# A change to a kernel

A Trainium2 kernel in raw Bass. Each change is traced through the code before it is run; then its result is given, and at the end why.

## The inputs

From the reference program:

~~~python
kernel_name = 'mk_decoder_preln_d1_seqx_r8_5c9738'
~~~

The reference program's inputs, by name, type and shape:

~~~text
x: float32 [4, 512, 128]
ctx_1024: float32 [4, 77, 128]
L0_attn_Wu: float32 [256, 128]
L0_attn_bu: float32 [256]
L0_attn_Wv: float32 [256, 128]
L0_attn_bv: float32 [256]
L0_attn_Wo: float32 [128, 256]
L0_attn_bo: float32 [128]
L0_attn_zero: float32 [8, 1]
L0_attn_pos: float32 [8, 255]
L0_xattn_Wq: float32 [128, 16, 64]
L0_xattn_Wk: float32 [128, 16, 64]
L0_xattn_Wv: float32 [128, 16, 64]
L0_xattn_Wo: float32 [16, 64, 128]
L0_xattn_proj: float32 [128, 64]
L0_ffn_router_w: float32 [8, 128]
L0_ffn_w_gate: float32 [8, 256, 128]
L0_ffn_w_up: float32 [8, 256, 128]
L0_ffn_w_down: float32 [8, 128, 256]
~~~

## The kernel

This version passes the check below. Parts that the changes do not touch are left out, as marked.

~~~python
import concourse.bass as bass
from concourse import mybir
from contextlib import ExitStack
F32 = mybir.dt.float32
F32R = mybir.dt.float32r
BF16 = mybir.dt.bfloat16
I32 = mybir.dt.int32
U32 = mybir.dt.uint32
ALU = mybir.AluOpType
ACT = mybir.ActivationFunctionType
AX = mybir.AxisListType
P = 128
NB = 4
POS = 512
TPB = POS // P
TILES = NB * TPB
D1 = 256
MH, MHD = 8, 32
CTX = 77
H, DH, M = 16, 64, 128
HA = P + 2
G = 4
NG = H // G
UNITS = H // 2
LAG = 3
E, HID = 8, 256
TOKENS = NB * POS
TOPK = 2
CAP = TOKENS
ROW = P + 2
PAD_ROW = E * CAP
BLOCKS = 40
RUN = TOPK * TOKENS // P + E - 1
RING = 8
XRING = 16
WRING = 8
AHEAD = 4
EARLY = 2 * RING
LATE = BLOCKS - EARLY
EBITS = 3
LN_EPS = 1e-5
RMS_EPS = 1e-8
RELU_EPS = 1e-3
RATIO = float(M) ** -0.5
NO_DEST = TOPK * TOKENS
def decoder_kernel(nc, x, ctxT, wuv, bu, bv, woaT, bo, coef, wk, wv, wq, wo, projT, router, wgu, wd,
                   out, xs, ys):
    with ExitStack() as ctx:
        def sb(name, shape, dt=F32, stack=ctx):
            return stack.enter_context(nc.sbuf_tensor(name, shape, dt))
        def sem(name):
            return ctx.enter_context(nc.semaphore(name))
        X = sb("X", [P, TILES, P])
# ... lines 54 to 63 left out
        ident = sb("ident", [P, P])
# ... lines 65 to 73 left out
        before = sb("before", [P, P], BF16)
# ... lines 75 to 80 left out
        base = sb("base", [P, E])
        table = sb("table", [1, BLOCKS], I32)
        word_of = sb("word_of", [1, BLOCKS // RING], I32)
        shifts = sb("shifts", [1, BLOCKS // RING, RING])
        with ExitStack() as first:
            def sa(name, shape, dt=F32):
                return sb(name, shape, dt, first)
            wuv_sb = sa("wuv_sb", [P, 2 * D1])
            projT_sb = sa("projT_sb", [P, 2 * M])
# ... lines 90 to 113 left out
        V_EPS, RSTD, STD, RMS, INV, SCALE, ONE_RSTD, NEG_SHIFT, SHIFT = range(9)
# ... lines 115 to 139 left out
        wgu_sb = sb("wgu_sb", [P, WRING, 2 * HID])
        xb = sb("xb", [P, XRING, ROW])
        xT = sb("xT", [P, 2, P])
        silu_g = sb("silu_g", [P, 2, HID])
        hid = sb("hid", [P, 2, HID])
        yo = sb("yo", [P, XRING, P])
        with ExitStack() as second:
            def sc(name, shape, dt=F32):
                return sb(name, shape, dt, second)
            relu_z = sc("relu_z", [P, 2, POS])
            q = sc("q", [P, 4, POS])
            rden = sc("rden", [P, 2, TPB])
        y_back = sb("y_back", [P, NB, TOPK, POS])
        bank = [ctx.enter_context(nc.psum_tensor(f"bank{i}", [P, POS], F32)) for i in range(2)]
        num = ctx.enter_context(nc.psum_tensor("num", [P, TPB, POS], F32))
        bank += [num[:, i, :] for i in range(4)]
        bank += [ctx.enter_context(nc.psum_tensor(f"bank{i}", [P, POS], F32)) for i in (6, 7)]
        bank = [b if i in (2, 3, 4, 5) else b[:, :] for i, b in enumerate(bank)]
        uv_bank, kv_bank, ks_bank, o_bank, t_bank = bank[0:2], bank[2:4], bank[4:6], bank[6], bank[7]
        fold_bank = uv_bank + ks_bank
        z_bank = bank[0:2]
# ... lines 161 to 186 left out
        z_full, relu_done, q_done = map(sem, ("z_full", "relu_done", "q_done"))
        num_done, rden_done, att_done = sem("num_done"), sem("rden_done"), sem("att_done")
        tb_full = sem("tb_full")
        ln3_stats, ln3_moments, ln3_step, y3_done, y3T_done, y3_twice = map(
# ... lines 191 to 193 left out
        dest_done, sent = sem("dest_done"), sem("sent")
        table_step = sem("table_step")
        ld_xb = [sem(f"ld_xb{j}") for j in range(XRING)]
        tx_full, xT_done = sem("tx_full"), sem("xT_done")
        gu_full, silu_done, hid_done = sem("gu_full"), sem("silu_done"), sem("hid_done")
        dn_full, yo_done = sem("dn_full"), sem("yo_done")
        y_sent = [sem(f"y_sent{j}") for j in range(XRING)]
        ld_y = [sem(f"ld_y{n}") for n in range(NB)]
        add_step = sem("add_step")
        stored = sem("stored")
        block = ctx.enter_context(nc.Block())
        def t_job(kind, n):
            order = [("xn", 0)]
            for m in range(1, NB):
                order += [("xn", m), ("y2", m - 1)]
            order += [("y2", NB - 1)]
            return order.index((kind, n))
        def split_matmul(ps, a_hi, a_lo, b_hi, b_lo, start=True, stop=True):
            nc.tensor.matmul(ps, a_hi, b_hi, start=start, stop=False)
            nc.tensor.matmul(ps, a_hi, b_lo, start=False, stop=False)
            return nc.tensor.matmul(ps, a_lo, b_hi, start=False, stop=stop)
        def batch(t, n):
            return t[:, n, :] if isinstance(n, int) else t[:, bass.ds(n, 1), :].rearrange("p a c -> p (a c)")
        def tile_of(n, t):
            return X[:, TPB * n + t, :] if isinstance(n, int) else \
                X[:, bass.ds(n * TPB + t, 1), :].rearrange("p a c -> p (a c)")
        xs_blocks = xs.rearrange("(a p) c -> p a c", p=P)
        x_view = x.rearrange("n (t p) d -> n p t d", p=P)
        out_view = out.rearrange("n (t p) d -> n p t d", p=P)
        ys_view = ys.rearrange("(n p a) d -> n p (a d)", n=NB, p=P)
        FILL_ROWS = xs_blocks.shape[1]
        CONSTS = 18 + RING
        WARM = 6
        FIRST = 3
        PE_MIXER, PE_Y2, ACT_Y2, DVE_Y2, POOL_LN2 = 2, 6, 6, 3, 2
        POOL_NORM = 3
        SCATTER = (10, 11, 12, 13)
        DVE_NORM = 0
        DVE_ROUTE = (3, 3, 3, 3, 3, 4, 4, 4)
        DVE_TABLE = 5
        ACT_Y3 = 5
        ACT_SECOND = 8
        PE_Y3, PE_LOGITS, PE_RANKS = 5, 6, 8
        ROUTE_STEPS = 21
        TAKEN_STEP, DIFF_STEP = 11, 13
        NEVER_ZERO = -1e-30
        FILLS = 3 * 16
        ROWS_EARLY, WORDS_EARLY, USED, ROWS_LATE, WORDS_LATE = 11, 14, 19, 32, 35
        LN1_STEPS = 10
        gu_bank, tx_bank, dn_bank = bank[0:2], bank[2:4], bank[4:6]
        def wait_past(eng, semaphore, value):
            if not isinstance(value, int) or value > 0:
                eng.wait_ge(semaphore, value)
        def over_batches(eng, body, end):
            body(0, None)
            for n in range(1, NB):
                body(n, n - 1)
            end()
        def wait_alone(eng, semaphore, value):
            eng.wait_ge(semaphore, value)
            if not isinstance(value, int):
                eng.sem_inc(waits_passed, 1)
        def pipeline(eng, stages, window=None, beside=None, late=None, moved=()):
            depth = max(lag for lag, _ in stages)
            def tick(i, j):
                for lag, fn in stages:
                    s = i * RING + (j - lag)
                    if 0 <= s < RUN and (fn, s) not in moved:
                        fn(s, (j - lag) % RING, i + (j - lag) // RING, *((j - lag,) if window else ()))
            for i in range(BLOCKS // RING):
                if late and i == EARLY // RING:
                    late()
                if window:
                    window(i)
                for j in range(RING):
                    tick(i, j)
                    for step in (beside or {}).get(i * RING + j, ()):
                        step()
            if window:
                window(BLOCKS // RING)
            for j in range(depth):
                tick(BLOCKS // RING, j)
        @block.sync
        def _(sp):
            for g in range(NG):
                part = slice(G // 2 * g, G // 2 * (g + 1))
                sp.dma_start(wk_sb[:, part, :], wk[:, part, :]).then_inc(ld_wk[g], 16)
# ... lines 281 to 306 left out
            def read_rows(first, last):
                for s in range(first, last):
                    rows_at[s] = sp.value_load(table[0:1, s:s + 1]).with_bounds(min_val=0, max_val=PAD_ROW)
            def load_rows(s):
                if s >= XRING:
                    sp.wait_ge(y_sent[s % XRING], s // XRING * 16)
                sp.dma_start(xb[:, s % XRING, :], xs[bass.ds(rows_at[s], P), :]).then_inc(ld_xb[s % XRING], 16)
            def load_weights(s):
                if s >= WRING:
                    sp.wait_ge(gu_full, s - WRING + 1)
                at = (rows_at[s] & ((E - 1) * CAP)).with_bounds(min_val=0, max_val=(E - 1) * CAP)
                sp.dma_start(wgu_sb[:, s % WRING, :], wgu_rows[bass.ds(at, CAP), :].rearrange("(p a) c -> p (a c)", p=P)
                             ).then_inc(ld_wgu[s % WRING], 16)
            sp.wait_ge(table_step, ROWS_EARLY)
            read_rows(0, AHEAD)
            for s in range(FIRST):
# ... lines 323 to 331 left out
            for s in range(WRING, EARLY):
# ... lines 333 to 335 left out
                load_weights(s)
            sp.wait_ge(table_step, ROWS_LATE)
            read_rows(EARLY, EARLY + XRING)
            for s in range(EARLY, EARLY + 2):
                load_weights(s)
# ... lines 341 to 343 left out
            for s in range(EARLY + 2, RUN):
                if s >= EARLY + XRING:
                    read_rows(s, s + 1)
                load_weights(s)
                load_rows(s)
            for j in (*range(RUN % XRING, XRING), *range(RUN % XRING)):
                sp.wait_ge(y_sent[j], len(range(j, RUN, XRING)) * 16)
            for n in range(NB):
                sp.dma_start(y_back[:, n, :, :].rearrange("p k c -> p (k c)"), ys_view[n, :, :]).then_inc(ld_y[n], 16)
# ... lines 353 to 357 left out
        def _(pool):
            g = nc.gpsimd
            made = []
            def const(ins):
                ins.then_inc(consts, 1)
                made.append(ins)
            const(g.memset(ident[:, :], 0.0))
            const(g.memset(p_mhalf[:, :], -0.5))
            const(g.memset(p_half[:, :], 0.5))
# ... lines 367 to 373 left out
            const(g.iota(iota_e[:, :], [[1, E]], base=0, channel_multiplier=0, allow_small_or_imprecise_dtypes=True))
            pool.wait_ge(consts, 11)
            const(g.affine_select(out=ident[:, :], in_=ident[:, :], compare_op=ALU.not_equal, fill=1.0,
                                  base=0, pattern=[[-1, P]], channel_multiplier=1))
            const(g.memset(vw[:, :, :, P:P + 1], 1.0))
# ... lines 379 to 381 left out
            const(g.affine_select(out=before[:, :], in_=before[:, :], compare_op=ALU.is_gt, fill=0.0,
                                  base=0, pattern=[[1, P]], channel_multiplier=-1))
            for j in range(RING):
                const(g.memset(shifts[:, :, j:j + 1], float(1 << EBITS * j)))
            const(g.iota(cap_e[:, :], [[CAP, E]], base=0, channel_multiplier=0, allow_small_or_imprecise_dtypes=True))
# ... lines 387 to 392 left out
            def ln1_chain(tiles, before):
# ... lines 394 to 407 left out
                for i, step in enumerate(steps):
                    pool.wait_ge(ln1_step, before + i)
                    step().then_inc(ln1_step, 1)
            def scales(n):
                pool.wait_ge(moments_done, TPB * (n + 1))
                ln1_chain(slice(TPB * n, TPB * (n + 1)), LN1_STEPS * n + 2)
            scales(0)
            def ln_rstd(var_ap, step_sem, count):
                g.tensor_scalar(var_eps[:, :], var_ap, LN_EPS, None, ALU.add).then_inc(step_sem, 1)
                pool.wait_ge(step_sem, count + 1)
                g.tensor_tensor(rstd[:, :], var_eps[:, :], p_mhalf[:, 0:TPB], ALU.pow).then_inc(step_sem, 1)
            def ln2(n):
                pool.wait_ge(ln2_moments, TPB * (n + 1))
                ln_rstd(moments_b[:, :, 1], ln2_step, 2 * n)
            def shortcut(n):
                pool.wait_ge(ln1_step, LN1_STEPS * (n + 1) + 2)
                pool.wait_ge(xn_done, TPB * (n + 1))
                for i in range(TPB * n, TPB * (n + 1)):
                    g.tensor_scalar(X[:, i, :], X[:, i, :], ln1[:, ONE_RSTD, i:i + 1], ln1[:, SHIFT, i:i + 1],
                                    ALU.mult, ALU.add).then_inc(shortcut_done, 1)
                if n == 0:
                    pool.wait_ge(ld_biaso, 16)
                pool.wait_ge(shortcut_done, TPB * (n + 1))
                g.tensor_tensor(X[:, TPB * n:TPB * (n + 1), :], X[:, TPB * n:TPB * (n + 1), :],
                                bias_o[:, :].unsqueeze(1).broadcast_to([P, TPB, P]), ALU.add).then_inc(biased, 1)
            for n in range(NB):
# ... lines 434 to 438 left out
                if n + 2 < NB:
                    scales(n + 2)
            pool.wait_ge(filled, FILLS)
            def third_norm(m):
                wait_alone(pool, ln3_moments, m * TPB + TPB)
                g.tensor_scalar(var_eps[:, :], moments_b[:, :, 1], LN_EPS, None, ALU.add).then_inc(ln3_step, 1)
                if not isinstance(m, int) or m > 0:
                    wait_alone(pool, sent, m * 16 * TOPK * TPB)
                pool.wait_ge(ln3_step, m * 2 + 1)
                g.tensor_tensor(rstd[:, :], var_eps[:, :], p_mhalf[:, 0:TPB], ALU.pow).then_inc(ln3_step, 1)
                g.tensor_copy(rows[:, :, :, P].bitcast(I32),
                              batch4(dest, m).rearrange("p a k t -> p (a k) t")).then_inc(dest_done, 1)
            def batch4(t, m):
                return t[:, m:m + 1, :, :] if isinstance(m, int) else t[:, bass.ds(m, 1), :, :]
            def scatter(m, t):
                if t == 0:
                    pool.wait_ge(dest_done, m + 1)
                    pool.sem_inc(waits_passed, 1)
                    wait_alone(pool, y3_twice, m + 1)
                    wait_alone(pool, route, m * ROUTE_STEPS + ROUTE_STEPS + 1)
                for k in range(TOPK):
                    g.indirect_dma_start(
                        out=xs, out_offset=bass.IndirectOffsetOnAxis(ap=slot_i[:, t, k:k + 1], axis=0),
                        in_=rows[:, k, t, :], in_offset=None).then_inc(sent, 16)
            def attention(n, m):
                for k in range(H):
                    if m is None and k == POOL_LN2:
                        ln2(NB - 1)
                    if m is not None and k == POOL_NORM:
                        third_norm(m)
                    for t in range(TPB):
                        if m is not None and k == SCATTER[t]:
                            scatter(m, t)
            def last_routing():
                third_norm(NB - 1)
            over_batches(pool, attention, last_routing)
            def send(s, j, turn):
                wait_alone(pool, yo_done, s + 1)
                g.indirect_dma_start(
                    out=ys, out_offset=bass.IndirectOffsetOnAxis(ap=xb[:, s % XRING, P:P + 1].bitcast(I32), axis=0),
                    in_=yo[:, s % XRING, :], in_offset=None, bounds_check=NO_DEST - 1, oob_is_err=False).then_inc(y_sent[s % XRING], 16)
            pipeline(pool, [(2, send)], beside={5: [lambda t=t: scatter(NB - 1, t) for t in range(TPB)]})
        @block.scalar
        def _(act):
            a = nc.scalar
            act.dma_start(projT_sb[0:DH, 0:M], projT).then_inc(ld_proj, 16)
            act.dma_start(projT_sb[DH:P, M:2 * M], projT).then_inc(ld_proj, 16)
            act.dma_start(X[:, 0:TPB, :], x_view[0, :, :, :]).then_inc(ld_x[0], 16)
            act.dma_start(ctxT_sb[:, :], ctxT).then_inc(ld_ctx, 16)
            a.preload_act_table(ACT.Silu)
            def copy(dst, src, **kw):
                return a.activation(dst, src, ACT.Copy, **kw)
            for g in range(NG):
                act.wait_ge(wk_full, g + 1)
                copy(key_hi[:, POS * g:POS * (g + 1)], fold_bank[g], scale=RATIO).then_inc(wk_hi_done, 1)
            act.wait_ge(ld_ctx, 16)
            copy(ctxT_hi[:, :], ctxT_sb[:, :]).then_inc(ctx_hi_done, 1)
            for g in range(NG):
                act.wait_ge(wvo_full, g + 1)
                copy(wvo_hi[:, POS * g:POS * (g + 1)], fold_bank[g]).then_inc(wvo_hi_done, 1)
            act.wait_ge(consts, CONSTS)
            def y2T_high(n):
                act.wait_ge(t_full, t_job("y2", n) + 1)
                copy(y2T_hi[:, n, :], t_bank).then_inc(y2T_hi_done, 1)
            def wq_high(g):
                act.wait_ge(wq_full, g + 1)
                copy(feat_hi[:, POS * g:POS * (g + 1)], uv_bank[0], scale=RATIO).then_inc(wq_hi_done, 1)
            for n in range(NB):
                def values(i):
                    f = NG * n + i
                    act.wait_ge(vw_full, f + 1)
                    if f >= 2:
                        act.wait_ge(ks_full, 2 * (f - 1))
                    copy(vw[:, i % 2, :, 0:P], kv_bank[1][0:CTX, :].rearrange("p (h d) -> p h d", h=G)).then_inc(vw_done, 1)
                def keep_kvw(u):
                    act.wait_ge(ks_full, UNITS * n + u + 1)
                    copy(kvw_sb[:, n, 2 * HA * u:2 * HA * (u + 1)], ks_bank[u % 2][:, 0:2 * HA]).then_inc(ks_free, 1)
                values(0)
                act.wait_ge(t_full, t_job("xn", n) + 1)
                if n:
                    act.wait_ge(uv_full, 4 * n)
                copy(xnT[:, :], t_bank).then_inc(t_free, 1)
                values(1)
                if n == 0:
                    act.wait_ge(ld_bias, 16 * 2)
                for i in range(4):
                    act.wait_ge(uv_full, 4 * n + i + 1)
                    if n and i == 2:
                        act.wait_ge(o_prod, n)
                    dst, bias = (v_hist[:, n, i, :], bias_v) if i < 2 else (u_sb[:, i - 2, :], bias_u)
                    a.activation(dst, uv_bank[i % 2], ACT.Silu, bias=bias[:, i % 2:i % 2 + 1]).then_inc(uv_evac, 1)
                keep_kvw(0)
# ... lines 531 to 538 left out
                keep_kvw(6)
                keep_kvw(7)
                if n:
                    y2T_high(n - 1)
            act.wait_ge(ks_free, UNITS * NB)
            act.wait_ge(wq_lo_done, NG)
            def turned_rows(m):
                act.wait_ge(tb_full, m + 1)
                copy(y3T[:, :], t_bank).then_inc(y3T_done, 1)
            def second_rows(m):
                act.wait_ge(y3_done, m * TPB + TPB)
                copy(rows[:, 1, :, 0:P], rows[:, 0, :, 0:P]).then_inc(y3_twice, 1)
            def second_silu(m):
                act.wait_ge(route, m * ROUTE_STEPS + DIFF_STEP + 1)
                a.activation(l_silu[:, :], l_diff[:, :], ACT.Silu).then_inc(silu_w_done, 1)
            def attention(n, m):
                for k in range(H):
                    f = n * H + k
                    act.wait_ge(z_full, f + 1)
                    wait_past(act, q_done, f - 1)
                    a.activation(relu_z[:, k % 2, :], z_bank[k % 2], ACT.Relu).then_inc(relu_done, 1)
                    wait_past(act, num_done, (f - 3) * TPB)
                    act.wait_ge(relu_done, f + 1)
                    if f == 0:
                        act.wait_ge(o_prod, NB)
                    copy(q[:, k % 4, :], relu_z[:, k % 2, :], bias=RELU_EPS).then_inc(q_done, 1)
                    if m is None and k == ACT_Y2:
                        y2T_high(NB - 1)
                    if m is not None and k == ACT_Y3:
                        turned_rows(m)
                        second_rows(m)
                    if m is not None and k == ACT_SECOND:
                        second_silu(m)
            over_batches(act, attention, lambda: None)
            def keep_x(s, j, turn):
                act.wait_ge(tx_full, s + 1)
                copy(xT[:, j % 2, :], tx_bank[j % 2][:, 0:P]).then_inc(xT_done, 1)
            def gate(s, j, turn):
                act.wait_ge(gu_full, s + 1)
                a.activation(silu_g[:, j % 2, :], gu_bank[j % 2][:, 0:HID], ACT.Silu).then_inc(silu_done, 1)
            def weigh(s, j, turn):
                act.wait_ge(dn_full, s + 1)
                a.activation(yo[:, s % XRING, :], dn_bank[j % 2][:, 0:P], ACT.Copy,
                             scale=xb[:, s % XRING, P + 1:P + 2]).then_inc(yo_done, 1)
            pipeline(act, [(0, keep_x), (1, gate), (2, weigh)], beside={
                2: [lambda: turned_rows(NB - 1)],
                3: [lambda: second_rows(NB - 1)],
                4: [lambda: second_silu(NB - 1)]})
        @block.vector
        def _(dve):
            v = nc.vector
            def lo(dst, src, hi, scale=1.0, op=ALU.mult):
                return v.scalar_tensor_tensor(dst, src, scale, hi, op, ALU.subtract)
            def first_moments(n):
                dve.wait_ge(ld_x[n], 16)
                for t in range(TPB * n, TPB * (n + 1)):
                    v.bn_stats(stats[:, t, :], X[:, t, :]).then_inc(stats_done, 1)
                dve.wait_ge(stats_done, TPB * (n + 1))
                for t in range(TPB * n, TPB * (n + 1)):
                    v.bn_aggr(moments[:, t, :], stats[:, t, :]).then_inc(moments_done, 1)
            def wk_low(g):
                dve.wait_ge(wk_hi_done, g + 1)
                part = slice(POS * g, POS * (g + 1))
                lo(key_lo[:, part], fold_bank[g], key_hi[:, part], RATIO).then_inc(wk_lo_done, 1)
            def wvo_low(g):
                dve.wait_ge(wvo_hi_done, g + 1)
                part = slice(POS * g, POS * (g + 1))
                lo(wvo_lo[:, part], fold_bank[g], wvo_hi[:, part]).then_inc(wvo_lo_done, 1)
            v.memset(warm[:, :], 1.0).then_inc(warm_set, 1)
            v.memset(projT_sb[0:DH, M:2 * M], 0.0).then_inc(apart, 1)
            v.memset(projT_sb[DH:P, 0:M], 0.0).then_inc(apart, 1)
            v.memset(wo_sb[0:DH, :, P:2 * P], 0.0).then_inc(apart, 1)
            v.memset(wo_sb[DH:P, :, 0:P], 0.0).then_inc(apart, 1)
# ... lines 612 to 618 left out
            def first_norm(n):
                dve.wait_ge(ln1_step, LN1_STEPS * (n + 1) + 2)
                if n:
                    dve.wait_ge(t_full, t_job("xn", n - 1) + 1)
                for t in range(TPB * n, TPB * (n + 1)):
                    v.tensor_scalar(xn[:, t % TPB, :], X[:, t, :], moments[:, t, 0:1], ln1[:, SCALE, t:t + 1],
                                    ALU.subtract, ALU.mult).then_inc(xn_done, 1)
            first_norm(0)
            steps = [0]
            def conv(ins):
                steps[0] += 1
                ins.then_inc(conv_step, 1)
            def residual(n):
                dve.wait_ge(o_full, n + 1)
                dve.wait_ge(biased, n + 1)
                part = X[:, TPB * n:TPB * (n + 1), :].rearrange("p t c -> p (t c)")
                v.tensor_tensor(part, part, o_bank, ALU.add).then_inc(o_free, 1)
                dve.wait_ge(o_free, n + 1)
                for t in range(TPB):
                    v.bn_stats(stats[:, t, :], X[:, TPB * n + t, :]).then_inc(ln2_stats, 1)
                dve.wait_ge(ln2_stats, TPB * (n + 1))
                for t in range(TPB):
                    v.bn_aggr(moments_b[:, t, :], stats[:, t, :]).then_inc(ln2_moments, 1)
            def second_norm(n):
                dve.wait_ge(ln2_step, 2 * (n + 1))
                for t in range(TPB):
                    v.tensor_scalar(y2[:, t, :], X[:, TPB * n + t, :], moments_b[:, t, 0:1], rstd[:, t:t + 1],
                                    ALU.subtract, ALU.mult).then_inc(y2_done, 1)
            def y2T_low(n):
                dve.wait_ge(y2T_hi_done, n + 1)
                lo(y2T_lo[:, n, :], t_bank, y2T_hi[:, n, :]).then_inc(t_free, 1)
            def wq_low(g):
                dve.wait_ge(wq_hi_done, g + 1)
                part = slice(POS * g, POS * (g + 1))
                lo(feat_lo[:, part], uv_bank[0], feat_hi[:, part], RATIO).then_inc(wq_lo_done, 1)
            def keys(n, i):
                f = NG * n + i
                dve.wait_ge(kp_full, f + 1)
                if f >= 2:
                    dve.wait_ge(ks_full, 2 * (f - 1))
                v.tensor_scalar(kp[:, i % 2, :], kv_bank[0][0:CTX, :], 0.0, RELU_EPS, ALU.max, ALU.add).then_inc(kp_done, 1)
# ... lines 660 to 662 left out
            for n in range(NB):
                def convolve(m):
                    for j in range(2):
                        if m == n:
                            conv(v.tensor_scalar(acc[:, n % 2, j, :], v_hist[:, 0, j, :], coef_sb[:, j, m:m + 1], None, ALU.mult))
                        else:
                            dve.wait_ge(conv_step, steps[0] - 1)
                            conv(v.scalar_tensor_tensor(acc[:, n % 2, j, :], v_hist[:, n - m, j, :], coef_sb[:, j, m:m + 1],
                                                        acc[:, n % 2, j, :], ALU.mult, ALU.add))
# ... lines 672 to 706 left out
            def over(ap, dim, shape):
                return ap.unsqueeze(dim).broadcast_to(shape)
            logits = o_bank[:, 0:TPB * E].rearrange("p (t e) -> p t e", e=E)
            rank = o_bank[:, 64:64 + TPB * E].rearrange("p (t e) -> p t e", e=E)
            total = o_bank[:, 128:128 + E]
            tcount = [0]
            def table_steps(first, count, start, stop):
                for make, wait in blocks_table(first, count)[start:stop]:
                    if wait and tcount[0]:
                        dve.wait_ge(table_step, tcount[0])
                    tcount[0] += 1
                    make().then_inc(table_step, 1)
            o = slice(0, 1)
            def blocks_table(first, count):
                steps = []
                def tstep(make, wait=True):
                    steps.append((make, wait))
# ... lines 724 to 726 left out
                index = seq[o, 0:count]
                tstep(lambda: v.scalar_tensor_tensor(t_cnt[o, :], base[o, :], 0.0 if early else float(P - 1), cap_e[o, :],
                                                     ALU.add, ALU.subtract))
                tstep(lambda: v.tensor_scalar(t_cnt[o, :], t_cnt[o, :], 7, None, ALU.arith_shift_right))
                tstep(lambda: v.tensor_copy(t_nb[o, :], t_cnt[o, :]))
                if not early:
                    tstep(lambda: v.tensor_tensor(t_nb[o, :], t_nb[o, :], t_used[o, 0:E], ALU.add))
                tstep(lambda: v.tensor_tensor(t_prod[o, :, :], tri[o, :, :], t_nb[o, :].unsqueeze(1).broadcast_to([1, E, E]), ALU.mult))
                tstep(lambda: v.tensor_scalar(t_jump[o, :], t_nb[o, :], -float(P), float(CAP), ALU.mult, ALU.add), False)
                if not early:
                    tstep(lambda: v.scalar_tensor_tensor(t_jump[o, :], t_skip[o, :], float(P), t_jump[o, :], ALU.mult, ALU.add))
                tstep(lambda: v.tensor_reduce(t_end[o, :], t_prod[o, :, :], AX.X, ALU.add))
# ... lines 739 to 743 left out
                if early:
                    tstep(lambda: v.tensor_scalar(table[o, 0:count], t_sum[o, 1, 0:count], float(PAD_ROW), None, ALU.min))
                else:
                    tstep(lambda: v.tensor_scalar(table[o, first:first + count], t_sum[o, 1, 0:count], t_first[o, 0:1],
                                                  float(PAD_ROW), ALU.add, ALU.min))
                assert len(steps) == (ROWS_EARLY if early else ROWS_LATE - USED)
                words = slice(first // RING, (first + count) // RING)
                tstep(lambda: v.scalar_tensor_tensor(t_sum[o, 0, 0:count], t_sum[o, 0, 0:count], float(E - 1),
                                                     shifts[o, 0:count // RING, :].rearrange("p a b -> p (a b)"),
# ... lines 753 to 765 left out
            def weighted_sum(n, h):
                f = n * H + h
                dve.wait_ge(num_done, f * TPB + TPB)
                banks = num[:, 2 * (h % 2):2 * (h % 2) + 2, 0:2 * HA].rearrange("p b (t c) -> p b t c", t=2)
                v.reciprocal(rden[:, h % 2, :].rearrange("p (b t) -> p b t", t=2), banks[:, :, :, P]).then_inc(rden_done, 1)
                wait_past(dve, att_done, f * TPB)
                dve.wait_ge(rden_done, f + 1)
                for t in range(TPB):
                    v.scalar_tensor_tensor(tile_of(n, t), banks[:, t // 2, t % 2, 0:P], rden[:, h % 2, t:t + 1], tile_of(n, t),
                                           ALU.mult, ALU.add).then_inc(att_done, 1)
            def third_moments(m):
                wait_alone(dve, att_done, m * H * TPB + H * TPB)
                for t in range(TPB):
                    v.bn_stats(stats[:, t, :], tile_of(m, t)).then_inc(ln3_stats, 1)
                wait_alone(dve, ln3_stats, m * TPB + TPB)
                for t in range(TPB):
                    v.bn_aggr(moments_b[:, t, :], stats[:, t, :]).then_inc(ln3_moments, 1)
            def third_norm(m):
                dve.wait_ge(ln3_step, m * 2 + 2)
                for t in range(TPB):
                    v.tensor_scalar(rows[:, 0, t, 0:P], tile_of(m, t), moments_b[:, t, 0:1], rstd[:, t:t + 1],
                                    ALU.subtract, ALU.mult).then_inc(y3_done, 1)
            def routing(m):
                count = [0]
                def step(make, wait=True):
                    if wait:
                        wait_alone(dve, route, m * ROUTE_STEPS + count[0] + 1)
                    count[0] += 1
                    make().then_inc(route, 1)
                kk, ke, e3 = [P, TPB, TOPK], [P, TPB, TOPK, E], [P, TPB, E]
                def top():
                    dve.wait_ge(logits_full, m + 1)
                    for t in range(TPB):
                        step(lambda: v.max(top_v[:, t, :], logits[:, t, :]), False)
                def top_index():
                    for t in range(TPB):
                        step(lambda: v.max_index(top_i[:, t, :], top_v[:, t, :], logits[:, t, :]), t == 0)
                def choose():
                    step(lambda: v.tensor_copy(top_f[:, :, :], top_i[:, :, 0:TOPK]))
                    step(lambda: v.tensor_tensor(chosen[:, :, :, :], over(top_f[:, :, :], 3, ke),
                                                 iota_e[:, :].unsqueeze(1).unsqueeze(1).broadcast_to(ke), ALU.is_equal))
                def take():
                    step(lambda: v.tensor_tensor(taken[:, :, :], chosen[:, :, 0, :], chosen[:, :, 1, :], ALU.add))
                def difference():
                    step(lambda: v.tensor_tensor(l_diff[:, :], top_v[:, :, 1], top_v[:, :, 0], ALU.subtract), False)
                    step(lambda: v.tensor_scalar(l_diff[:, :], l_diff[:, :], NEVER_ZERO, None, ALU.min))
                def slots():
                    dve.wait_ge(rank_full, m + 1)
                    step(lambda: v.tensor_tensor(slot_e[:, :, :], rank, over(base[:, :], 1, e3), ALU.add), False)
                    step(lambda: v.tensor_tensor(slot_k[:, :, :, :], chosen[:, :, :, :], over(slot_e[:, :, :], 2, ke), ALU.mult))
                def places():
                    step(lambda: v.tensor_reduce(slot_f[:, :, :], slot_k[:, :, :, :], AX.X, ALU.add))
                    step(lambda: v.tensor_tensor(base[:, :], base[:, :], total, ALU.add), False)
                    step(lambda: v.tensor_copy(slot_i[:, :, :], slot_f[:, :, :]))
                def weights():
                    weight = rows[:, :, :, P + 1]
                    step(lambda: v.reciprocal(l_inv[:, :], l_diff[:, :]), False)
                    dve.wait_ge(silu_w_done, m + 1)
                    step(lambda: v.tensor_tensor(weight[:, 1, :], l_silu[:, :], l_inv[:, :], ALU.mult))
                    step(lambda: v.tensor_scalar(weight[:, 0, :], weight[:, 1, :], -1.0, 1.0, ALU.mult, ALU.add))
                    assert count[0] == ROUTE_STEPS, count[0]
# ... lines 827 to 848 left out
            def last_routing():
                third_moments(NB - 1)
            over_batches(dve, attention, last_routing)
            def hidden(s, j, turn):
                dve.wait_ge(silu_done, s + 1)
                v.tensor_tensor(hid[:, j % 2, :], gu_bank[j % 2][:, HID:2 * HID], silu_g[:, j % 2, :], ALU.mult).then_inc(hid_done, 1)
# ... lines 855 to 864 left out
            for n in range(NB):
                dve.wait_ge(ld_y[n], 16)
                part = X[:, TPB * n:TPB * (n + 1), :].rearrange("p t c -> p (t c)")
                for k in range(TOPK):
                    v.tensor_tensor(part, part, y_back[:, n, k, :], ALU.add).then_inc(add_step, 1)
                    if k == 0:
                        dve.wait_ge(add_step, 2 * n + 1)
        @block.tensor
        def _(pe):
            def transposes(dst, srcs):
                for i, src in enumerate(srcs):
                    last = nc.tensor.transpose(dst[:, P * i:P * (i + 1)], src, ident[:, :])
                return last
            pe.wait_ge(warm_set, 1)
            for i in range(WARM):
                nc.tensor.matmul(t_bank, warm[:, 0:P], warm[:, :], start=True, stop=True)
            def project(ps, w, g):
                for i in range(G // 2):
                    last = nc.tensor.matmul(ps[:, 2 * M * i:2 * M * (i + 1)], w[:, G // 2 * g + i, :], projT_sb[:, :],
                                            start=True, stop=True)
                return last
            pe.wait_ge(ld_proj, 32)
            pe.wait_ge(apart, 2)
# ... lines 888 to 891 left out
            for g in range(NG):
                pe.wait_ge(ld_wvo[g // 2], 48)
                pe.wait_ge(wk_lo_done, g + 1)
                for i in range(G // 2):
                    last = nc.tensor.matmul(fold_bank[g][:, 2 * P * i:2 * P * (i + 1)], wv_sb[:, G // 2 * g + i, :],
                                            wo_sb[:, G // 2 * g + i, :], start=True, stop=True)
                last.then_inc(wvo_full, 1)
            def turn(kind, n):
                if t_job(kind, n):
                    pe.wait_ge(t_free, t_job(kind, n))
            def mixer_out(n):
                pe.wait_ge(o_prod, n + 1)
                if n == 0:
                    pe.wait_ge(ld_woa, 16)
                else:
                    pe.wait_ge(o_free, n)
                for t in range(TPB):
                    part = slice(P * t, P * (t + 1))
                    for j in range(2):
                        last = nc.tensor.matmul(o_bank[:, part], acc[:, n % 2, j, part], woa_sb[:, j, :],
                                                start=j == 0, stop=j == 1)
                last.then_inc(o_full, 1)
            def y2_back(n):
                pe.wait_ge(y2_done, TPB * (n + 1))
                turn("y2", n)
                transposes(t_bank, [y2[:, t, :] for t in range(TPB)]).then_inc(t_full, 1)
            for n in range(NB):
                c_hi, c_lo = (c[:, CTX * n:CTX * (n + 1)] for c in (ctxT_hi, ctxT_lo))
# ... lines 920 to 932 left out
                def kvw(u):
                    job = UNITS * n + u
                    if job >= 2:
                        pe.wait_ge(ks_free, job - 1)
                    pe.wait_ge(kp_done, NG * n + u // 2 + 1)
                    pe.wait_ge(vw_done, NG * n + u // 2 + 1)
                    for i in range(2):
                        h = 2 * (u % 2) + i
                        last = nc.tensor.matmul(ks_bank[u % 2][:, HA * i:HA * (i + 1)], kp[:, (u // 2) % 2, M * h:M * (h + 1)],
                                                vw[:, (u // 2) % 2, h, :], start=True, stop=True)
                    last.then_inc(ks_full, 1)
# ... lines 944 to 949 left out
                turn("xn", n)
                transposes(t_bank, [xn[:, t, :] for t in range(TPB)]).then_inc(t_full, 1)
                context(1)
                if n == 0:
                    pe.wait_ge(ld_wuv, 16)
                pe.wait_ge(t_free, t_job("xn", n) + 1)
                for i in range(4):
# ... lines 957 to 960 left out
                    w = slice(P * ((i + 2) % 4), P * ((i + 2) % 4 + 1))
                    nc.tensor.matmul(uv_bank[i % 2], wuv_sb[:, w], xnT[:, :], start=True, stop=True).then_inc(uv_full, 1)
                    if n and i == 0:
                        mixer_out(n - 1)
# ... lines 965 to 984 left out
            def features(n, h):
                wait_past(pe, relu_done, n * H + h - 1)
                part = slice(M * h, M * (h + 1))
                split_matmul(z_bank[h % 2], feat_hi[:, part], feat_lo[:, part], batch(y2T_hi, n), batch(y2T_lo, n)
                             ).then_inc(z_full, 1)
            def numerators(n, h):
                f = n * H + h
                pe.wait_ge(q_done, f + 1)
                kvw_h = batch(kvw_sb[:, :, HA * h:HA * (h + 1)], n)
                for t in range(TPB):
                    part = slice(P * t, P * (t + 1))
                    if t % 2 == 0:
                        wait_past(pe, att_done, (f - 2) * TPB + t + 2)
                    nc.tensor.matmul(num[:, 2 * (h % 2) + t // 2, HA * (t % 2):HA * (t % 2 + 1)], q[:, h % 4, part], kvw_h,
                                     start=True, stop=True).then_inc(num_done, 1)
            def turn_rows(m):
                pe.wait_ge(y3_done, m * TPB + TPB)
                transposes(t_bank, [rows[:, 0, t, 0:P] for t in range(TPB)]).then_inc(tb_full, 1)
            def router_logits(m):
                pe.wait_ge(y3T_done, m + 1)
                pe.wait_ge(route, m * ROUTE_STEPS + 1)
                for t in range(TPB):
                    last = nc.tensor.matmul(o_bank[:, E * t:E * (t + 1)], y3T[:, P * t:P * (t + 1)], router_sb[:, :],
                                            start=t == 0, stop=t == TPB - 1, skip_group_check=True)
                last.then_inc(logits_full, 1)
            def ranks(m):
                pe.wait_ge(route, m * ROUTE_STEPS + TAKEN_STEP + 1)
                nc.tensor.matmul(o_bank[:, 64:64 + TPB * E], before[:, :], taken[:, :, :].rearrange("p t e -> p (t e)"),
                                 start=True, stop=False, skip_group_check=True)
                for t in range(TPB):
                    if t + 1 < TPB:
                        nc.tensor.matmul(o_bank[:, 64 + E * (t + 1):64 + E * TPB].rearrange("p (a e) -> p a e", e=E), ones_bf[:, :],
                                         taken[:, t, :].unsqueeze(1).broadcast_to([P, TPB - 1 - t, E]),
                                         start=False, stop=False, skip_group_check=True)
                    last = nc.tensor.matmul(o_bank[:, 128:128 + E], ones_bf[:, :], taken[:, t, :],
                                            start=False, stop=t == TPB - 1, skip_group_check=True)
                last.then_inc(rank_full, 1)
            def attention(n, m):
                for k in range(H):
                    features(n, k)
                    if k >= LAG:
                        numerators(n, k - LAG)
                    elif m is not None:
                        numerators(m, k - LAG + H)
                    if m is None:
                        if k == PE_MIXER:
                            mixer_out(NB - 1)
                        if k == PE_Y2:
                            y2_back(NB - 1)
                        if k == H - 1:
                            pe.wait_ge(t_free, 2 * NB)
                    else:
                        if k == PE_Y3:
                            turn_rows(m)
                        if k == PE_LOGITS:
                            router_logits(m)
                        if k == PE_RANKS:
                            ranks(m)
            def last_routing():
                for h in range(H - LAG, H):
                    numerators(NB - 1, h)
            over_batches(pe, attention, last_routing)
            pe.wait_ge(table_step, WORDS_EARLY)
            pe.wait_ge(att_done, (NB * H - 1) * TPB)
            pe.wait_ge(ld_wd, 16)
            def turn_x(s, j, turn, offset):
                pe.wait_ge(ld_xb[s % XRING], s // XRING * 16 + 16)
                wait_past(pe, xT_done, s - 1)
                nc.tensor.transpose(tx_bank[j % 2][:, 0:P], xb[:, s % XRING, 0:P], ident[:, :]).then_inc(tx_full, 1)
            def gate_up(s, j, turn, offset):
                pe.wait_ge(ld_wgu[s % WRING], s // WRING * 16 + 16)
                pe.wait_ge(xT_done, s + 1)
                wait_past(pe, hid_done, s - 1)
                for c in range(2 * HID // P):
                    part = slice(P * c, P * (c + 1))
                    last = nc.tensor.matmul(gu_bank[j % 2][:, part], wgu_sb[:, s % WRING, part], xT[:, j % 2, :],
                                            start=True, stop=True)
                last.then_inc(gu_full, 1)
            def down(s, j, turn, offset):
                e = expert(offset)
                pe.wait_ge(hid_done, s + 1)
                wait_past(pe, yo_done, s - 1)
                for c in range(2):
                    part = slice(P * c, P * (c + 1))
                    last = nc.tensor.matmul(dn_bank[j % 2][:, 0:P], hid[:, j % 2, part], one_expert(wd_sb[:, bass.ds(e, 1), part]),
                                            start=c == 0, stop=c == 1)
                last.then_inc(dn_full, 1)
            words = []
            def load_experts(i):
                words[:] = [pe.value_load(word_of[0:1, bass.ds(w, 1)]) if not isinstance(w, int) or 0 <= w < BLOCKS // RING
                            else None for w in (i - 1, i)]
            def expert(offset):
                word = words[0] if offset < 0 else words[1]
                return ((word >> (EBITS * (offset % RING))) & (E - 1)).with_bounds(min_val=0, max_val=E - 1)
            def one_expert(ap):
                return ap.rearrange("p a c -> p (a c)")
            pipeline(pe, [(0, turn_x), (1, gate_up), (2, down)], load_experts, beside={
                2: [lambda: turn_rows(NB - 1)],
                3: [lambda: router_logits(NB - 1)],
                4: [lambda: ranks(NB - 1)]},
                late=lambda: pe.wait_ge(table_step, WORDS_LATE))
def kernel(**inputs):
    import numpy as np
    import concourse.bacc as bacc
    from concourse.bass_utils import run_bass_kernel_spmd
    w = {k.replace("L0_", ""): np.asarray(v) for k, v in inputs.items()}
    coef = np.concatenate([w["attn_zero"], w["attn_pos"][:, :NB - 1]], axis=1)
    arrays = {
        "x": w["x"],
        "ctxT": w["ctx_1024"].transpose(2, 0, 1).reshape(P, NB * CTX),
        "wuv": np.concatenate([w["attn_Wu"].T, w["attn_Wv"].T], axis=1),
        "bu": w["attn_bu"].reshape(2, P).T,
        "bv": w["attn_bv"].reshape(2, P).T,
        "woaT": w["attn_Wo"].T.reshape(2, P, P).transpose(1, 0, 2),
        "bo": np.tile(w["attn_bo"].reshape(1, P), (P, 1)),
        "coef": np.repeat(coef, MHD, axis=0).reshape(2, P, NB).transpose(1, 0, 2),
        "wk": w["xattn_Wk"].transpose(1, 2, 0).reshape(H // 2, P, P).transpose(1, 0, 2),
        "wv": w["xattn_Wv"].transpose(1, 2, 0).reshape(H // 2, P, P).transpose(1, 0, 2),
        "wq": w["xattn_Wq"].transpose(1, 2, 0).reshape(H // 2, P, P).transpose(1, 0, 2),
        "wo": w["xattn_Wo"].reshape(H // 2, P, P).transpose(1, 0, 2),
        "projT": w["xattn_proj"].T,
        "router": w["ffn_router_w"].T,
        "wgu": np.concatenate([w["ffn_w_gate"].transpose(0, 2, 1), w["ffn_w_up"].transpose(0, 2, 1)], axis=2),
        "wd": w["ffn_w_down"].transpose(2, 0, 1).reshape(2, P, E, P).transpose(1, 2, 0, 3).reshape(P, E, HID),
    }
    nc = bacc.Bacc("TRN2", target_bir_lowering=False, num_devices=1)
    feed, args = {}, []
    for name, a in arrays.items():
        feed["in_" + name] = np.ascontiguousarray(a)
        args.append(nc.dram_tensor("in_" + name, a.shape, F32, kind="ExternalInput").ap())
    out = nc.dram_tensor("out", (NB, POS, P), F32, kind="ExternalOutput").ap()
    dispatched = nc.dram_tensor("dispatched", (PAD_ROW + P, ROW), F32, kind="Internal").ap()
    expert_out = nc.dram_tensor("expert_out", (TOPK * TOKENS, P), F32, kind="Internal").ap()
    decoder_kernel(nc, *args, out, dispatched, expert_out)
    r = run_bass_kernel_spmd(nc, [feed], core_ids=[0])
    return r.results[0]["out"]
~~~

## The check

Each version is built for the chip and then run in the instruction-level simulator with its race detector on. The run must end, and the outputs must be finite and agree with the reference within bounds. A version can fail by a data race, a semaphore race, a deadlock, NaN or inf, wrong values, a read of memory that it has not written, or a refusal by the build. The simulator fills memory that was never written with NaN and refuses most reads of bytes that still belong to an earlier tile.

## Change 1, to the kernel above

~~~diff
--- before.py
+++ after.py
@@ -241,6 +241,8 @@
         ROWS_EARLY, WORDS_EARLY, USED, ROWS_LATE, WORDS_LATE = 11, 14, 19, 32, 35
         LN1_STEPS = 10
         gu_bank, tx_bank, dn_bank = bank[0:2], bank[2:4], bank[4:6]
+        def turned_x(s, j):
+            return (t_bank, o_bank)[s][:, 0:P] if s < 2 else tx_bank[j % 2][:, 0:P]
         def wait_past(eng, semaphore, value):
             if not isinstance(value, int) or value > 0:
                 eng.wait_ge(semaphore, value)
@@ -477,7 +479,7 @@
                 g.indirect_dma_start(
                     out=ys, out_offset=bass.IndirectOffsetOnAxis(ap=xb[:, s % XRING, P:P + 1].bitcast(I32), axis=0),
                     in_=yo[:, s % XRING, :], in_offset=None, bounds_check=NO_DEST - 1, oob_is_err=False).then_inc(y_sent[s % XRING], 16)
-            pipeline(pool, [(2, send)], beside={5: [lambda t=t: scatter(NB - 1, t) for t in range(TPB)]})
+            pipeline(pool, [(2, send)], beside={4: [lambda t=t: scatter(NB - 1, t) for t in range(TPB)]})
         @block.scalar
         def _(act):
             a = nc.scalar
@@ -572,7 +574,7 @@
             over_batches(act, attention, lambda: None)
             def keep_x(s, j, turn):
                 act.wait_ge(tx_full, s + 1)
-                copy(xT[:, j % 2, :], tx_bank[j % 2][:, 0:P]).then_inc(xT_done, 1)
+                copy(xT[:, j % 2, :], turned_x(s, j)).then_inc(xT_done, 1)
             def gate(s, j, turn):
                 act.wait_ge(gu_full, s + 1)
                 a.activation(silu_g[:, j % 2, :], gu_bank[j % 2][:, 0:HID], ACT.Silu).then_inc(silu_done, 1)
@@ -1040,17 +1042,24 @@
                             router_logits(m)
                         if k == PE_RANKS:
                             ranks(m)
+            words = []
+            def load_experts(i):
+                words[:] = [pe.value_load(word_of[0:1, bass.ds(w, 1)]) if not isinstance(w, int) or 0 <= w < BLOCKS // RING
+                            else None for w in (i - 1, i)]
             def last_routing():
                 for h in range(H - LAG, H):
+                    if h == H - 1:
+                        pe.wait_ge(table_step, WORDS_EARLY)
+                        load_experts(0)
                     numerators(NB - 1, h)
             over_batches(pe, attention, last_routing)
-            pe.wait_ge(table_step, WORDS_EARLY)
-            pe.wait_ge(att_done, (NB * H - 1) * TPB)
             pe.wait_ge(ld_wd, 16)
             def turn_x(s, j, turn, offset):
                 pe.wait_ge(ld_xb[s % XRING], s // XRING * 16 + 16)
                 wait_past(pe, xT_done, s - 1)
-                nc.tensor.transpose(tx_bank[j % 2][:, 0:P], xb[:, s % XRING, 0:P], ident[:, :]).then_inc(tx_full, 1)
+                if s == 2:
+                    pe.wait_ge(att_done, (NB * H - 1) * TPB)
+                nc.tensor.transpose(turned_x(s, j), xb[:, s % XRING, 0:P], ident[:, :]).then_inc(tx_full, 1)
             def gate_up(s, j, turn, offset):
                 pe.wait_ge(ld_wgu[s % WRING], s // WRING * 16 + 16)
                 pe.wait_ge(xT_done, s + 1)
@@ -1069,16 +1078,15 @@
                     last = nc.tensor.matmul(dn_bank[j % 2][:, 0:P], hid[:, j % 2, part], one_expert(wd_sb[:, bass.ds(e, 1), part]),
                                             start=c == 0, stop=c == 1)
                 last.then_inc(dn_full, 1)
-            words = []
-            def load_experts(i):
-                words[:] = [pe.value_load(word_of[0:1, bass.ds(w, 1)]) if not isinstance(w, int) or 0 <= w < BLOCKS // RING
-                            else None for w in (i - 1, i)]
             def expert(offset):
                 word = words[0] if offset < 0 else words[1]
                 return ((word >> (EBITS * (offset % RING))) & (E - 1)).with_bounds(min_val=0, max_val=E - 1)
             def one_expert(ap):
                 return ap.rearrange("p a c -> p (a c)")
-            pipeline(pe, [(0, turn_x), (1, gate_up), (2, down)], load_experts, beside={
+            def next_experts(i):
+                if i:
+                    load_experts(i)
+            pipeline(pe, [(0, turn_x), (1, gate_up), (2, down)], next_experts, beside={
                 2: [lambda: turn_rows(NB - 1)],
                 3: [lambda: router_logits(NB - 1)],
                 4: [lambda: ranks(NB - 1)]},
~~~

### Trace

1. The diff in order.
 - `turned_x(s, j)`: block 0 maps to `t_bank` (bank 7), block 1 to `o_bank` (bank 6), later blocks to `tx_bank[j % 2]` (`num` slots 0 and 1).
 - Pool: the last batch's `scatter` moves from beside 5 to beside 4.
 - ACT `keep_x`: its source becomes `turned_x(s, j)`.
 - PE `last_routing`: `words` and `load_experts` are defined earlier, and the `table_step` wait for 14 and `load_experts(0)` now precede `numerators(3, 15)`.
 - PE: the `att_done` wait for (4*16-1)*4 = 252 leaves the head of the pipeline and sits in `turn_x` at s == 2.
 - PE: the transpose's destination becomes `turned_x(s, j)`.
 - PE: `next_experts(i)` replaces `load_experts` as window and skips i = 0.

2. Names and operands. `turned_x` is defined in the enclosing function after `t_bank`, `o_bank` and `tx_bank`, so ACT and PE both see it. Both banks are [P, POS] fp32 APs, and `[:, 0:P]` is 512 bytes in one bank. An fp32 transpose from SBUF into PSUM and an ACT read from PSUM are legal. `words` is a list filled in place; `expert` reads `words[1]` for offsets 0 to 7 while i = 0. `load_experts(0)` gives [None, word 0], the pair the old window(0) gave. window(1) loads words 0 and 1, and window(5) loads 4 and None. At i = 0 the first `down` is at j = 2 with offset 0, so `words[1]` is used and the None is never shifted.

3. Bank 7 at block 0. Earlier user: `turn_rows(2)` wrote it, and ACT's `turned_rows(2)` read it and raised `y3T_done` to 3. PE passed `pe.wait_ge(y3T_done, m + 1)` in `router_logits(2)`, long before the pipeline, so that read is over. Next user: `turn_rows(3)`, run after tick 2. Could it overwrite block 0 before `keep_x(0)` copies it? Tick 1 contains `gate_up(0)`, with `pe.wait_ge(xT_done, s + 1)` = 1, and `keep_x(0)` is what makes it 1. The line closes this.

4. Bank 6 at block 1, next user. `router_logits(3)` runs after tick 3. Tick 2 contains `gate_up(1)`, which waits for `xT_done` 2, the completion of `keep_x(1)`. `ranks(3)` is later still. Accumulation bits: `router_logits` has `start=t == 0`, and on trn2 that clears the bits of the whole bank over the written quadrants, per the Trainium skill's page on PSUM. Stale bits from the transpose in columns 0 to 127 therefore cannot turn the logits into sums. `ranks` starts afresh in the same way.

5. Bank 6 at block 1, earlier readers. Question: can DVE still be reading `rank` or `total` of batch 2 when PE transposes? Formerly the first new write was `router_logits(3)`, guarded by `route >= 64`; `turn_x(1)` has no `route` wait. Batch 2's reads lie in `top`, `top_index`, `slots` and `places`. After the `base` addition that reads `total`, the `slot_i` step waits with `wait_alone` on `route` for every step before it, that addition included. PE's own path: `numerators(3, 15)` has f = 63 and at t = 0 waits for `att_done` 61*4+2 = 246, at t = 2 for 248. Those increments come from `weighted_sum(3, 13)` and earlier. The DVE attention body is left out, but `DVE_ROUTE` holds only 3 and 4. A second witness: sixteen full early blocks need batch 2 counted (1024 pairs per batch; two batches guarantee only 9 full blocks, three guarantee 17), so the early table reads `base` after batch 2's addition, and PE waits for the first 14 of its steps. Either path puts the bank 6 reads before PE's write. Ordered, as far as the printed lines show.

6. The other banks that the pipeline writes.
 - Banks 0 and 1 (`gu_bank`, `z_bank`): `gate_up(0)` at tick 1 now precedes the `att_done` wait. The last reads are ACT's Relu for f = 62 and 63. `numerators(3, 15)` waits for `q_done` 64, and ACT issues that copy after `act.wait_ge(relu_done, f + 1)`. Both Relu reads are finished.
 - `num` slots 0 and 1 (`tx_bank`): first written at s = 2, directly after the 252 wait, which covers all of `weighted_sum(3, 14)`. Block 3 follows in queue order.
 - `num` slots 2 and 3 (`dn_bank`): read by `weighted_sum(3, 15)`. `down(0)` at tick 2 waits for `hid_done` 1, and DVE reaches `hidden(0)` only after `third_moments(3)` waits for `att_done` 256. Closed.

7. `turn_x` spacing. s = 2 waits for `xT_done` 1 and s = 3 for 2; their banks have no earlier block. s = 4 reuses slot 0 and waits for 3, which is `keep_x(2)`. A middle trip, s = 17, has j = 1 and waits for 16, which is block 15 on the same slot. The last, s = 38, waits for 37. `tx_full` and `xT_done` counts are unchanged, and PE and ACT compute the same s and j in both calls.

8. The earlier `table_step` wait. Can it lock? DVE's `weighted_sum(3, 15)` waits for `num_done` 256, which now comes after PE has seen step 14. A lock arises only if one of the first 14 table steps is issued after that `weighted_sum`. The placing code is in left-out lines (attention and blocks_table partly). Printed evidence: `DVE_TABLE = 5`, an index beside `DVE_NORM` and `DVE_ROUTE`; DVE's `last_routing` holds only `third_moments`; `table_steps` takes start and stop, so steps may be spread over heads 5 and up. Two per head would finish 14 at head 11. The needed inputs, batch 2's `base`, do not depend on numerator 15. Not shown to lock, and this is the main open point. The register load itself reads `word_of` after step 14, as before.

9. Pool scatter at beside 4. Order is now send(0), send(1), send(2), then `scatter(3, 0..3)`, then send(3). `send(2)` needs `yo_done` 3, ACT's `weigh(2)` in tick 4. The scatter needs `dest_done` 4, `y3_twice` 4 (ACT beside 3) and `route` 85, which needs `ranks(3)` (PE beside 4) and `second_silu(3)` (ACT beside 4). Does any of these need a later send? `y_sent` is awaited only by `load_rows(s)` for s >= 16 and at the end. PE's and ACT's first ticks use blocks 0 to 5, so there is no cycle. The operands `slot_i` and `rows` are guarded by the same waits. Early loads read full blocks whose rows belong to batches 0 to 2, while the scatter writes batch 3's rows; one fewer preceding send changes no guard on that.

10. Weighing. The bank 6 and bank 7 detours, the `gu_bank` exposure and the Pool move each end at a printed wait. The riskiest new access is PE's write into `o_bank` at block 1: closed forward by `gate_up(1)`'s `xT_done` wait, backward by the batch 2 route chain behind `table_step` 14 and `att_done`. A deadlock through the earlier table wait stays possible only if unseen DVE code issues early table steps after head 15. The version is expected to pass.

Verdict before the run: it passes the check (chance of passing: 85 in 100).

### Result

The version passed the check. It also gave the right result on a Trainium2 chip.

## Why change 1 passed

A near version failed with a data race:

~~~text
PsumBankConflict: PSUM bank conflict (core 0): Activation READ(bank7) and the earlier PE WRITE(bank7) both use PSUM bank 7, partitions 0-31, and nothing orders them: the earlier instruction is PE instruction #768 and engine Activation is only synchronized with PE instructions through #767.
Prior Instruction I-4384 :  PE Matmult wait:S[ld_xb1]>=16 out=[dt.float32@bank7_set+128:[[512, 128], [1, 128]]] in=[dt.float32@ident_set:[[128, 128], [1, 128]], dt.float32@xb_set+130:[[2080, 128], [1, 128]]] start_tensor_calc=True stop_tensor_calc=True is_transpose=True tile_size=(128, 128) tile_position=(0, 0)  update:S[tx_full]++1
[cut]
~~~

From that version to this one:

~~~diff
--- before.py
+++ after.py
@@ -243,5 +243,5 @@
         gu_bank, tx_bank, dn_bank = bank[0:2], bank[2:4], bank[4:6]
         def turned_x(s, j):
-            return t_bank[:, P * s:P * (s + 1)] if s < 2 else tx_bank[j % 2][:, 0:P]
+            return (t_bank, o_bank)[s][:, 0:P] if s < 2 else tx_bank[j % 2][:, 0:P]
         def wait_past(eng, semaphore, value):
             if not isinstance(value, int) or value > 0:
~~~

The easiest place to break is the first pair of transposes. In `turn_x`, `wait_past(pe, xT_done, s - 1)` gives 0 for block 1, so no wait is emitted: PE may transpose block 1 while ACT's `keep_x(0)`, released by `tx_full` 1, still reads block 0.

That is harmless only because `(t_bank, o_bank)[s][:, 0:P]` puts block 0 in bank 7 and block 1 in bank 6. The near version used `t_bank[:, P * s:P * (s + 1)]`: disjoint columns, same bank. Its message names that pair: the PE write waits on `ld_xb1`, goes to `bank7_set+128` and is instruction #768, while ACT, reading bank 7, is synchronized only through #767.

The deciding rule is the Trainium skill's PSUM page: two engines collide on one bank and quadrant even at disjoint columns. The message applies the same rule: it names bank 7 and partitions 0-31, one quadrant.

The next users are held in the code. `turn_rows(3)` follows `gate_up(0)`, which needs `xT_done` 1. `router_logits(3)` follows `gate_up(1)`, which needs 2. Blocks 2 and 3 use `num` slots 0 and 1, whose last reader is covered by the `att_done` wait for 252.

The trace in hindsight. Steps 3 and 4 decided it by following banks 7 and 6 to their next users. No step states that block 1 has no `xT_done` wait, so the separate banks, the property the near version lacks, are listed in step 1 but never given as a reason; step 7 starts at s = 2.

Step 9 is loose in a detail: "first ticks use blocks 0 to 5". Beside 4 follows tick 4, whose highest block is 4. Step 2 is false in a detail: "offsets 0 to 7 while i = 0". Only `down` calls `expert`, with lag 2, so at i = 0 its offsets are 0 to 5; blocks 6 and 7 come at i = 1 through `words[0]`.

Step 8 rested on left-out DVE lines, and "Two per head would finish 14 at head 11" is a guess. Step 5 used the left-out attention body partly, and step 9's early-load claim left-out lines. The pass settles step 8's deadlock doubt in the simulator, and the chip run gave the right result.

To carry over. When a transpose is moved to another PSUM bank, check for each block without a wait whether the other engine may still be reading the previous block in that same bank; separate columns do not help.
